# A change to a kernel

A Trainium2 kernel in raw Bass. Each change is traced through the code before it is run; then its result is given, and at the end why.

## The inputs

From the reference program:

~~~python
kernel_name = 'mk_conv_attn_hybrid_d4_conv_nchw512_r4_16571d'
~~~

The reference program's inputs, by name, type and shape:

~~~text
x: float32 [16, 128, 16, 16]
L0_conv_memory: float32 [256, 128]
L1_conv_w1: float32 [384, 128]
L1_conv_b1: float32 [384]
L1_conv_wa: float32 [128, 128]
L1_conv_ba: float32 [128]
L1_conv_wb: float32 [384, 128]
L1_conv_bb: float32 [384]
L1_conv_w2: float32 [128, 128]
L1_conv_b2: float32 [128]
L2_attn_wq: float32 [128, 128]
L2_attn_wk: float32 [128, 128]
L2_attn_wv: float32 [128, 128]
L2_attn_wo: float32 [128, 16]
L2_ffn_gate_w: float32 [16, 128]
L2_ffn_wg: float32 [16, 512, 128]
L2_ffn_wu: float32 [16, 512, 128]
L2_ffn_wd: float32 [16, 128, 512]
L2_ffn_swg: float32 [256, 128]
L2_ffn_swu: float32 [256, 128]
L2_ffn_swd: float32 [128, 256]
L3_attn_w_qkv: float32 [384, 128]
L3_attn_w_out: float32 [128, 128]
L3_ffn_W_router: float32 [128, 8]
L3_ffn_W1: float32 [8, 128, 512]
L3_ffn_b1: float32 [8, 512]
L3_ffn_W2: float32 [8, 512, 128]
L3_ffn_b2: float32 [8, 128]
~~~

## The kernel

This version passes the check below. Parts that the changes do not touch are left out, as marked.

~~~python
from contextlib import ExitStack
import concourse.bass as bass
from concourse import mybir
import numpy as np
F32 = mybir.dt.float32
BF16 = mybir.dt.bfloat16
I32 = mybir.dt.int32
U32 = mybir.dt.uint32
ALU = mybir.AluOpType
ACT = mybir.ActivationFunctionType
AX = mybir.AxisListType
P = 128
C = 128
B, HH, WW = 16, 16, 16
T = HH * WW
NT = B * T // P
MEM = 256
NH, HD = 8, 16
TOPK = 2
SLOTS = 80 * P
ROW = C + 1
BH = B * NH
# ... lines 23 to 27 left out
    def sb(self, name, shape, dt=F32):
        return self.ctx.enter_context(self.nc.sbuf_tensor(name, shape, dt))
    def ps(self, name, shape, dt=F32):
        return self.ctx.enter_context(self.nc.psum_tensor(name, shape, dt))
    def sem(self, name):
        self.sems.append(self.nc.alloc_semaphore(name))
        return self.sems[-1]
# ... lines 35 to 137 left out
        self.both = s.sb(name + "_both", [P, 2, B])
# ... lines 139 to 145 left out
        self.summed = s.sem(name + "_summed")
        self.step = s.sem(name + "_step")
        self.rstd = s.sem(name + "_rstd")
def norm_vector(dve, g, keep, eps=1e-5):
# ... lines 150 to 174 left out
def fill_slots(sp, xs_dram, empty, stored):
    rows = xs_dram.rearrange("(n p) c -> p n c", p=P)
# ... lines 177 to 179 left out
def memory_lookup(nc, top, memory, xs_dram, keep):
    with ExitStack() as ctx:
# ... lines 182 to 189 left out
        row = s.sb("row", [P, 2, 2, C])
# ... lines 191 to 193 left out
        ps_row = [s.ps(f"ps_row{i}", [P, 512]) for i in range(2)]
# ... lines 195 to 208 left out
        added = s.sem("l0_added")
# ... lines 210 to 305 left out
            def add(b, u, early):
                dve.wait_ge(turned, b + 1)
                dve.tensor_tensor(keep.xc[:, b, :], keep.xc[:, b, :], ps_row[u][:, 0:T], ALU.add).then_inc(added, 1)
# ... lines 309 to 323 left out
def gates(nc, top, w1_rows, w1_t, b1, wa_t, ba, wb_t, bb, w2_t, b2, keep):
    with ExitStack() as ctx:
# ... lines 326 to 336 left out
        sums = s.sb("sums", [P, 5, B])
# ... lines 338 to 354 left out
        summed = s.sem("l1_summed")
# ... lines 356 to 393 left out
        def _(dve):
            with dve.Fori(B // 2, B) as b:
                dve.tensor_scalar(pad[:, b, 1:17, 1:17], keep.xc[:, b, :].rearrange("p (h w) -> p h w", w=WW),
                                  keep.rstd2[:, bass.ds(b, 1)], keep.shift2[:, bass.ds(b, 1)], ALU.mult, ALU.add).then_inc(padded_dve, 1)
# ... lines 398 to 402 left out
            for n, src in enumerate((pad[:, :, 1, 1:17], pad[:, :, 16, 1:17], pad[:, :, 1:17, 1], pad[:, :, 1:17, 16])):
                dve.tensor_reduce(edge[:, n, :], src, AX.X, ALU.add).then_inc(summed, 1)
            dve.tensor_reduce(sums[:, STAY, :], inner, AX.XY, ALU.add).then_inc(summed, 1)
            dve.wait_ge(summed, 5)
            dve.tensor_tensor(diff[:, 0, :], edge[:, 0, :], edge[:, 1, :], ALU.subtract).then_inc(summed, 1)
            dve.tensor_tensor(diff[:, 1, :], edge[:, 2, :], edge[:, 3, :], ALU.subtract).then_inc(summed, 1)
            dve.wait_ge(summed, 7)
            for n, (d, op) in enumerate(((0, ALU.add), (0, ALU.subtract), (1, ALU.add), (1, ALU.subtract))):
                dve.tensor_tensor(sums[:, n, :], sums[:, STAY, :], diff[:, d, :], op).then_inc(summed, 1)
# ... lines 412 to 414 left out
            dve.tensor_scalar(bsum[:, 1:2], bsum[:, 0:1], float(T), None, ALU.mult).then_inc(pool_sb, 1)
# ... lines 416 to 426 left out
            dve.tensor_tensor(hat[:], hat[:], peak[:, None, :].to_broadcast([P, 3, B]), ALU.subtract).then_inc(soft, 1)
# ... lines 428 to 434 left out
            dve.tensor_tensor(gate[:], gate[:], peak[:, None, :].to_broadcast([P, 3, B]), ALU.mult).then_inc(soft, 1)
            dve.wait_ge(soft, 10)
            for half, (a, b) in enumerate(((0, 1), (1, 0))):
                rows = slice(64 * half, 64 * half + 64)
                dve.tensor_copy(keep.gate[rows, 0, :], gate[rows, a, :]).then_inc(soft, 1)
                dve.tensor_copy(keep.gate[rows, 1, :], gate[rows, b, :]).then_inc(soft, 1)
            dve.tensor_copy(keep.gate[:, 2, :], gate[:, 2, :]).then_inc(soft, 1)
            dve.tensor_scalar(mixed[:], gate[:, 0, :], b1s[:, 0:1], None, ALU.mult).then_inc(soft, 1)
            for k in (1, 2):
                dve.wait_ge(soft, 15 + k)
                dve.scalar_tensor_tensor(mixed[:], gate[:, k, :], b1s[:, k:k + 1], mixed[:], ALU.mult, ALU.add).then_inc(soft, 1)
# ... lines 446 to 448 left out
        def _(pe):
            pe.wait_ge(w_in, 16 * 8)
            pe.wait_ge(summed, 11)
# ... lines 452 to 464 left out
def shifted_convolution(nc, top, xs_dram, keep):
    with ExitStack() as ctx:
        s = Space(nc, ctx, keep.spent)
        w2g = s.sb("w2g", [P, 2, 3, C])
        both = s.sb("both", [P, 2, 5, C])
# ... lines 470 to 477 left out
        added = s.sem("cv_added")
# ... lines 479 to 487 left out
        def _(dve):
            def gate(b, u, early):
                if not early:
                    dve.wait_ge(joined, b - 1)
                for k in range(3):
                    dve.tensor_scalar(w2g[:, u, k, :], keep.w2t[:], keep.gate[:, k, bass.ds(b, 1)], None,
                                      ALU.mult).then_inc(gated, 1)
            def add(b, u, early):
                dve.wait_ge(shifted, b + 1)
                if not early:
                    dve.wait_ge(turned, b - 1)
                dve.scalar_tensor_tensor(xnew[:, u].rearrange("p a b -> p (a b)"), ps_z[u][:, 0:T],
                                         keep.zbias[:, bass.ds(b, 1)], keep.xc[:, b, :], ALU.add, ALU.add).then_inc(added, 1)
# ... lines 501 to 506 left out
        def _(act):
            def copy(b, u, early):
# ... lines 509 to 511 left out
                act.activation(both[:, u, 0:4, :], ps_both[u][:, 0, :].rearrange("p (a b) -> p a b", b=C), ACT.Copy).then_inc(copied, 1)
                act.activation(both[:, u, 4, :], ps_both[u][:, 1, 0:C], ACT.Copy).then_inc(copied, 1)
            def store(b, u, early):
                act.wait_ge(turned, b + 1)
                act.activation(keep.t[:, bass.ds(2 * b, 2), :], ps_t[u][:, 0:T].rearrange("p (a b) -> p a b", b=C),
                               ACT.Copy).then_inc(stored, 1)
            lagged(act, B, 2, [(6, store), (2, copy)])
        @block.tensor
        def _(pe):
# ... lines 521 to 528 left out
            def shift(b, u, early):
                pe.wait_ge(copied, 2 * b + 2)
                if not early:
                    pe.wait_ge(added, b - 1)
# ... lines 533 to 536 left out
            def turn(b, u, early):
                pe.wait_ge(added, b + 1)
# ... lines 539 to 544 left out
class TokenNorm:
    def __init__(self, s, keep, name, first=0, end=NT, eps=1e-5):
        self.keep, self.first, self.end, self.eps = keep, first, end, eps
# ... lines 548 to 562 left out
    def finish(self, dve):
# ... lines 564 to 567 left out
        dve.scalar_tensor_tensor(shift, self.mv[:, :, 0], -1.0, scale, ALU.mult, ALU.mult).then_inc(self.ready, 1)
def soft_projections(nc, top, wqkv, wo, q_dram, keep):
    NG = 3 * NH
    with ExitStack() as ctx:
# ... lines 572 to 592 left out
        spread = s.sem("r_spread")
# ... lines 594 to 600 left out
        summed = s.sem("r_summed")
# ... lines 602 to 609 left out
        def _(sp):
            sp.dma_start(w[:], wqkv).then_inc(w_in, 16)
            sp.dma_start(wos[:], wo).then_inc(w_in, 16)
            for i in range(4):
                sp.wait_ge(unpacked, 3 * NT // 4 * (i + 1))
                part = slice(i * B * T // 4, (i + 1) * B * T // 4)
                sp.dma_start(q_dram[:, part], q_t[:, part]).then_inc(q_out, 16)
            sp.wait_ge(q_out, 64)
# ... lines 618 to 624 stand in the diff
            for n, (v, pat) in enumerate(((wod[:], [0, HD]), (keep.head8[:], None))):
                more = [pat] if pat else []
                pool.affine_select(out=v, in_=v, compare_op=ALU.is_ge, fill=0.0, base=0,
                                   pattern=[[-HD, NH]] + more, channel_multiplier=1).then_inc(spread, 1)
            pool.wait_ge(spread, 5)
            for n, (v, pat) in enumerate(((wod[:], [0, HD]), (keep.head8[:], None))):
                more = [pat] if pat else []
                pool.affine_select(out=v, in_=v, compare_op=ALU.is_ge, fill=0.0, base=HD - 1,
                                   pattern=[[HD, NH]] + more, channel_multiplier=-1).then_inc(spread, 1)
            def soften(j, u, early):
# ... lines 635 to 637 left out
                pool.tensor_tensor(soft[:, u], ex[:, u], inv[:, u, :, None].to_broadcast([P, NG, HD]), ALU.mult).then_inc(softened, 1)
            lagged(pool, NT, 2, [(6, soften)])
        @block.scalar
        def _(act):
# ... lines 642 to 651 left out
            def unpack(j, u, early):
                act.wait_ge(soft_turned, j + 1)
                act.activation(q_t[:, bass.ds(j * P, P)], ps_t[u][:, 0:P], ACT.Copy).then_inc(unpacked, 1)
                act.activation(keep.k_t[:, bass.ds(j * P, P)], ps_t[u][:, P:2 * P], ACT.Copy).then_inc(unpacked, 1)
                if not early:
                    act.wait_ge(mixed, j - 1)
                act.activation(vt[:, u, :], ps_t[u][:, 2 * P:3 * P], ACT.Copy).then_inc(unpacked, 1)
# ... lines 659 to 662 left out
        def _(dve):
# ... lines 664 to 674 left out
            def centre(j, u, early):
# ... lines 676 to 678 left out
                dve.tensor_tensor(e[:, u], ps_q[u][:, 0:3 * C].rearrange("p (g d) -> p g d", d=HD),
                                  peak[:, u, :, None].to_broadcast([P, NG, HD]), ALU.subtract).then_inc(centred, 1)
            def add_up(j, u, early):
# ... lines 682 to 684 left out
                dve.tensor_reduce(total[:, u, :], ex[:, u], AX.X, ALU.add).then_inc(summed, 1)
            def invert(j, u, early):
                dve.wait_ge(summed, j + 1)
# ... lines 688 to 690 left out
            def v_out(j, u, early):
                dve.wait_ge(mixed, j + 1)
                dve.tensor_copy(keep.vp[:, j, :, 0:HD], ps_v[u][:, 0:C].rearrange("p (h d) -> p h d", d=HD)).then_inc(v_ready, 1)
            norm_of.collect(dve)
            norm_of.finish(dve)
            dve.wait_ge(spread, 7)
            lagged(dve, NT, 2, [(6, add_up), (4, find_peak), (6, invert), (4, centre), (10, v_out), (2, x_out)])
        @block.tensor
        def _(pe):
            def turn(j, u, early):
# ... lines 701 to 703 left out
                pe.transpose(ps_x[u][:, 0:P], xn[:, u, :], keep.ident[:]).then_inc(turned, 1)
# ... lines 705 to 709 left out
            def turn_soft(j, u, early):
# ... lines 711 to 713 left out
                for n in range(3):
                    last = pe.transpose(ps_t[u][:, n * P:(n + 1) * P], soft[:, u, n * NH:(n + 1) * NH, :], keep.ident[:])
# ... lines 716 to 722 left out
            pe.wait_ge(spread, 7)
            lagged(pe, NT, 2, [(9, mix), (7, turn_soft), (3, project), (1, turn)])
QUARTER = 64
GROUP = 4
NGROUP = T // GROUP
PER_Q = QUARTER // GROUP
ZR = 3
QX = 2
# ... lines 731 to 740 stand in the diff
        factor = s.sb("a_factor", [P, T + P])
# ... lines 742 to 749 stand in the diff
        inverse = held[3][:, 8:10, :].rearrange("p a b -> p (a b)")
        share = held[3][:, 6:8, :].rearrange("p a b -> p (a b)")
        ps_row = [s.ps(f"a_ps_row{i}", [P, 2, 512]) for i in range(2)]
        ps_back = [s.ps(f"a_ps_back{i}", [P, 512]) for i in range(2)]
# ... lines 754 to 761 left out
        score_held = s.sem("a_score_held")
# ... lines 763 to 767 left out
        peaked = s.sem("a_peaked")
        centred = s.sem("a_centred")
        exped = s.sem("a_exped")
        back_turned = s.sem("a_back_turned")
# ... lines 772 to 777 stand in the diff
        counted = s.sem("a_counted")
        block = ctx.enter_context(nc.Block())
        place = [[0], [1], [2, 3], [0, 1]]
        chunks = [1, 1, 2, 2]
        units = [(None, 0, b, (0,)) for b in range(B)]
        for i in range(PER_Q):
            units += [(i, 1, b, (0,)) for b in range(B) if 14 * b // B == i]
            units += [(i, 2, b, (0, 1)) for b in range(B // 2) if 1 + 3 * b // 2 == i]
        for i in range(PER_Q):
            units += [(PER_Q + i, 2, b, (0, 1)) for b in range(B // 2, B) if 3 * (b - B // 2) // 2 == i]
            units += [(PER_Q + i, 3, b, (0,)) for b in range(B) if 3 + 11 * b // B == i]
        for i in range(PER_Q):
            units += [(2 * PER_Q + i, 3, b, (1,)) for b in range(B) if 3 + 11 * b // B == i]
        U = len(units)
        assert U == 5 * B
        items = [(n, k) for n in range(U) for k in units[n][3]]
        item_no = {item: no for no, item in enumerate(items)}
        def by_dve(n):
            return units[n][0] is None or units[n][0] < PER_Q
        dve_units = sum(by_dve(n) for n in range(U))
        def wait_spread(eng, n):
            if by_dve(n):
                eng.wait_ge(qx_dve, n + 1)
            else:
                eng.wait_ge(qx_pool, n - dve_units + 1)
        def units_at(g):
            return [n for n in range(U) if units[n][0] == g]
        def items_before(q):
            return sum(units[n][0] is None or units[n][0] < PER_Q * q for n, _ in items)
        def score_buffer(no):
            return ps_score if no >= items_before(2) or no % 2 == 0 else ps_row[0][:, 1]
        def spread(eng, n, done):
            if n >= QX:
                eng.wait_ge(scored, item_no[n - QX, units[n - QX][3][-1]] + 1)
            eng.wait_ge(q_loaded[n % 4], 16 * (n // 4 + 1))
            eng.tensor_tensor(qx[:, n % QX], q_in[:, n % 4, :, None].to_broadcast([P, QUARTER, NH]),
                              keep.head8[:, None, :].to_broadcast([P, QUARTER, NH]), ALU.mult).then_inc(done, 1)
        back_no = {}
        for g in range(NGROUP):
            for k in range(chunks[g // PER_Q]):
                back_no[g, k] = len(back_no)
        def before(no):
            return (no + 1) // 2, no // 2
        def sums_at(g):
            q, i = divmod(g, PER_Q)
# ... lines 823 to 828 stand in the diff
            def score(n, k):
                _, q, b, _ = units[n]
                no = item_no[n, k]
                wait_spread(pe, n)
                if no >= items_before(2):
                    pe.wait_ge(score_held, no)
                elif no >= 2:
                    pe.wait_ge(score_held, no - 1)
                pe.matmul(score_buffer(no)[:], keep.k_t[:, (2 * b + k) * P:(2 * b + k + 1) * P],
                          qx[:, n % QX], start=True, stop=True).then_inc(scored, 1)
            def turn_rows(g):
                q = g // PER_Q
                pe.wait_ge(score_held, items_before(q))
                if g >= 2:
                    pe.wait_ge(scanned, GROUP * (g - 1))
# ... lines 844 to 851 stand in the diff
                pe.wait_ge(exped, g + 1)
                for k in range(chunks[q]):
                    no = back_no[g, k]
                    if no >= 2:
                        a, d = before(no - 1)
                        if no % 2 == 0:
                            pe.wait_ge(back_act, a)
                        else:
                            pe.wait_ge(back_dve, d)
                    for i in range(GROUP):
                        last = pe.transpose(ps_back[no % 2][:, i * P:(i + 1) * P],
                                            z[:, g % ZR, i, k * P:(k + 1) * P], keep.ident[:])
                    last.then_inc(back_turned, 1)
            def weigh(q, m):
                n = PAIRS * q + m
                if m == 0:
# ... lines 868 to 887 stand in the diff
            for g in range(NGROUP):
                beside = [(n, k) for n in units_at(g) for k in units[n][3]]
                if g + 1 < NGROUP:
                    turn_rows(g + 1)
                for q, m in sums_at(g):
                    weigh(q, m)
                for item in beside[:2]:
# ... lines 895 to 905 stand in the diff
                _, q, b, _ = units[n]
                no = item_no[n, k]
# ... lines 908 to 915 stand in the diff
                    no = back_no[g, k]
                    if no % 2 == 0:
# ... lines 918 to 926 stand in the diff
                act.activation(z[:, g % ZR, :, 0:wide], z[:, g % ZR, :, 0:wide], ACT.Exp, scale=10.0).then_inc(exped, 1)
            for k in range(2):
                act.wait_ge(share_ready, k + 1)
                act.activation(factor[:, T * k:T + P * k], share[:, P:] if k else steps, ACT.Exp, scale=10.0).then_inc(factor_ready, 1)
            for n in range(B):
                hold(n, 0)
# ... lines 933 to 944 stand in the diff
                g, i = divmod(r, GROUP)
                nk = chunks[g // PER_Q]
                if i == 0:
# ... lines 948 to 954 left out
                at = i * nk * P
                dve.scalar_tensor_tensor(y[:, r % (YR * GROUP), 1:r + 2], y[:, (r - 1) % (YR * GROUP), 0:r + 1], 1.0,
                                         ps_row[g % 2][:, at // 512, at % 512:at % 512 + r + 1],
                                         ALU.add, ALU.mult).then_inc(scanned, 1)
            def top(g):
                at = g % YR * GROUP
                dve.wait_ge(scanned, GROUP * (g + 1))
                dve.tensor_reduce(peak[:, g % 2, :], y[:, at:at + GROUP, 1:GROUP * (g + 1) + 1],
                                  AX.X, ALU.max).then_inc(peaked, 1)
            def back(g):
                q = g // PER_Q
                for k in range(chunks[q]):
                    no = back_no[g, k]
                    if no % 2 == 1:
# ... lines 969 to 987 stand in the diff
                    return
                dve.wait_ge(added, PAIRS * q + m + 1)
                for b in (2 * m, 2 * m + 1):
# ... lines 991 to 998 left out
            for k in range(2):
                dve.tensor_scalar(share if k else steps, inverse, place_of[:, k:k + 1], 1.0, ALU.mult, ALU.min).then_inc(share_ready, 1)
            for n in range(B):
                spread(dve, n, qx_dve)
            for n in units_at(0):
                spread(dve, n, qx_dve)
            for g in range(NGROUP):
                for i in range(GROUP):
                    scan(GROUP * g + i)
# ... lines 1008 to 1028 left out
        def _(sp):
            for n in range(U):
                _, q, b, _ = units[n]
                if n >= 4:
                    wait_spread(sp, n - 4)
                at = T * b + QUARTER * q
                sp.dma_start(q_in[:, n % 4, :], q_dram[:, at:at + QUARTER]).then_inc(q_loaded[n % 4], 16)
        @block.gpsimd
        def _(pool):
            def centre(g):
                wide = GROUP * (g + 1)
                at = g % YR * GROUP
                pool.wait_ge(peaked, g + 1)
                if g >= ZR:
                    pool.wait_ge(back_turned, back_no[g - ZR, chunks[(g - ZR) // PER_Q] - 1] + 1)
                pool.tensor_tensor(z[:, g % ZR, :, 0:wide], y[:, at:at + GROUP, 1:wide + 1],
                                   peak[:, g % 2, :, None].to_broadcast([P, GROUP, wide]), ALU.subtract).then_inc(centred, 1)
            def add(q, m):
                n = PAIRS * q + m
                rows = slice(QUARTER * (q % 2), QUARTER * (q % 2) + QUARTER)
                pool.wait_ge(centred, centres)
                pool.wait_ge(qx_pool, expanded)
# ... lines 1051 to 1057 stand in the diff
            pool.wait_ge(cleared, 1)
            pool.memset(y[:, :, 0], 0.0).then_inc(cleared, 1)
            pool.memset(z[:].rearrange("p a b c -> p (a b c)"), 0.0).then_inc(cleared, 1)
            pool.wait_ge(cleared, 3)
            for g in range(NGROUP):
                for n in units_at(g + 1):
                    if not by_dve(n):
                        spread(pool, n, qx_pool)
                centre(g)
                centres = g + 1
                expanded = sum(not by_dve(n) and units[n][0] <= g + 1 for n in range(U))
                for q, m in (sums_at(g - 1) if g else []):
                    add(q, m)
                    pool.wait_ge(added, PAIRS * q + m + 1)
            for q, m in last_sums:
                add(q, m)
                pool.wait_ge(added, PAIRS * q + m + 1)
LOT = 4
HID = 512
KC = HID // P
XR = 8
# ... lines 1079 to 1092 left out
def load_experts(sp, m, up, down, b1=None, b2=None):
    half = m.n // 2
    for lot in range(2):
        part = slice(lot * half, (lot + 1) * half)
# ... lines 1097 to 1099 left out
    if b1 is not None:
        sp.dma_start(m.b1[:], b1).then_inc(m.down_in, 16)
        sp.dma_start(m.b2[:], b2[None, :, :].to_broadcast([P, m.n, C])).then_inc(m.down_in, 16)
def route(nc, top, m, router, loads, xn, keep):
    E, N = m.n, NT * m.n
    name = m.name
    with ExitStack() as ctx:
        s = Space(nc, ctx, keep.spent)
        def sb(what, shape, dt=F32):
            return s.sb(f"{name}_{what}", shape, dt)
        def sem(what):
            return s.sem(f"{name}_{what}")
# ... lines 1112 to 1116 left out
        both = sb("both", [P, NT, E])
# ... lines 1118 to 1120 left out
        at = sb("at", [P, NT])
        inv = sb("inv", [P, NT])
        idx = sb("idx", [P, NT])
        slot_f = sb("slot_f", [P, NT, TOPK])
        order_i = sb("order_i", [P, E], I32)
        order = sb("order", [P, E])
# ... lines 1127 to 1132 stand in the diff
        end = [sb(f"end{i}", [P, E]) for i in range(2)]
        first = sb("first", [P, E])
        passed = sb("passed", [P, m.tiles, E])
        of_f = sb("of_f", [P, m.tiles])
# ... lines 1137 to 1140 left out
        ps_all = s.ps(f"{name}_ps_all", [P, 512])
        w_in, const, numbered, copied = sem("w_in"), sem("const"), sem("numbered"), sem("copied")
        normed, turned, xt_ready, logits, lg_ready = (sem(x) for x in ("normed", "turned", "xt_ready", "logits", "lg_ready"))
        step, exped, ranked = sem("step"), sem("exped"), sem("ranked")
# ... lines 1145 to 1147 left out
            sp.dma_start(w[:], router).then_inc(w_in, 16)
            loads(sp)
        @block.gpsimd
        def _(pool):
# ... lines 1152 to 1160 stand in the diff
            pool.tensor_copy(number[:], number_i[:]).then_inc(const, 1)
            def copy(n, u, early):
                pool.wait_ge(normed, LOT * (n + 1))
                pool.tensor_copy(xn[1][:, bass.ds(LOT * n, LOT), 0:C], xn[0][:, bass.ds(LOT * n, LOT), 0:C]).then_inc(copied, 1)
# ... lines 1165 to 1176 left out
        def _(pe):
            def turn(n):
# ... lines 1179 to 1181 left out
                for i in range(LOT):
                    last = pe.transpose(ps_x[n % 2][:, i * P:(i + 1) * P], xn[0][:, LOT * n + i, 0:C], keep.ident[:])
# ... lines 1184 to 1191 left out
            pe.wait_ge(w_in, 16)
            for n in range(NT // LOT):
                turn(n)
                if n:
# ... lines 1196 to 1204 stand in the diff
                dve.wait_ge(turned, n + 1)
                if not early:
                    dve.wait_ge(logits, n - 1)
                dve.tensor_copy(xt[:, u].rearrange("p a b -> p (a b)"), ps_x[u][:]).then_inc(xt_ready, 1)
            def logits_out(n, u, early):
                dve.wait_ge(logits, n + 1)
                dve.tensor_copy(lg[:, bass.ds(LOT * n, LOT), :],
                                ps_l[u][:, 0:LOT * E].rearrange("p (a b) -> p a b", b=E)).then_inc(lg_ready, 1)
            norm_of.collect(dve)
# ... lines 1214 to 1220 stand in the diff
                done[0] += 1
                dve.wait_ge(step, done[0])
            def over(v):
                return v[:, :, None].to_broadcast([P, NT, E])
            orders = order[:, None, :].to_broadcast([P, NT, E])
            then(dve.tensor_reduce(at[:], lg[:], AX.X, ALU.max))
            then(dve.tensor_tensor(lg[:], lg[:], over(at), ALU.subtract))
            dve.wait_ge(exped, 1)
            then(dve.tensor_reduce(at[:], lg[:], AX.X, ALU.add))
            then(dve.reciprocal(inv[:], at[:]))
            then(dve.tensor_tensor(lg[:], lg[:], over(inv), ALU.mult))
            for k in range(TOPK):
                then(dve.tensor_reduce(m.weight[:, k, :], lg[:], AX.X, ALU.max))
                then(dve.tensor_tensor(tmp[:], lg[:], over(m.weight[:, k, :]), ALU.is_equal))
                then(dve.tensor_tensor(low[:], tmp[:], orders, ALU.mult))
                then(dve.tensor_reduce(idx[:], low[:], AX.X, ALU.min))
                then(dve.tensor_tensor(pick[k][:], orders, over(idx), ALU.is_equal))
                if k == 0:
                    then(dve.scalar_tensor_tensor(lg[:], pick[0][:], -4.0, lg[:], ALU.mult, ALU.add))
            dve.tensor_tensor(both[:], pick[0][:], pick[1][:], ALU.add).then_inc(ranked, 1)
# ... lines 1241 to 1244 left out
            dve.wait_ge(ranked, 3)
# ... lines 1246 to 1276 left out
def dispatch(nc, top, m, xs_dram, xn, shared, keep):
    with ExitStack() as ctx:
        s = Space(nc, ctx, keep.spent)
        sent = [s.sem(f"{m.name}_sent{i}") for i in range(4)]
        if shared is not None:
# ... lines 1282 to 1295 left out
            w_in, staged, turned, xt_ready, upped, silued, multiplied, h_turned, ht_ready, downed, added = (
# ... lines 1297 to 1315 left out
        def _(act):
            def stage(j, u, early):
                if not early:
                    act.wait_ge(turned, j - 1)
                act.activation(xs[:, u, :], xn[0][:, j, 0:C], ACT.Copy).then_inc(staged, 1)
# ... lines 1321 to 1325 left out
            def h_out(j, u, early):
# ... lines 1327 to 1329 left out
                act.activation(ht[:, u], ps_h[u][:, 0:H].rearrange("p (a b) -> p a b", b=P), ACT.Copy).then_inc(ht_ready, 1)
            lagged(act, NT, 2, [(0, stage), (4, silu), (6, h_out)])
        @block.vector
        def _(dve):
# ... lines 1334 to 1338 left out
            def multiply(j, u, early):
# ... lines 1340 to 1342 left out
                dve.tensor_tensor(hid[:, u, :], act_g[:, u, :], ps_u[u][:, H:2 * H], ALU.mult).then_inc(multiplied, 1)
            def add(j, u, early):
                dve.wait_ge(downed, j + 1)
                dve.tensor_tensor(keep.t[:, j, :], keep.t[:, j, :], ps_y[u][:, 0:C], ALU.add).then_inc(added, 1)
            lagged(dve, NT, 2, [(2, x_out), (4, multiply), (8, add)])
        @block.tensor
        def _(pe):
            def turn(j, u, early):
# ... lines 1351 to 1353 left out
                pe.transpose(ps_x[u][:, 0:P], xs[:, u, :], keep.ident[:]).then_inc(turned, 1)
# ... lines 1355 to 1366 left out
            def down_(j, u, early):
                pe.wait_ge(ht_ready, j + 1)
                if not early:
                    pe.wait_ge(added, j - 1)
# ... lines 1371 to 1377 left out
def experts(nc, top, m, xs_dram, ys_dram, keep):
    name, M = m.name, m.tiles
    with ExitStack() as ctx:
# ... lines 1381 to 1417 left out
        def _(pool):
# ... lines 1419 to 1423 left out
            def place(j, u, early):
# ... lines 1425 to 1437 left out
        def _(pe):
            def turn(j, u, early):
# ... lines 1440 to 1442 left out
                pe.transpose(ps_x[u % 2][:, 0:P], xin[:, u, 0:C], keep.ident[:]).then_inc(turned, 1)
# ... lines 1444 to 1464 left out
        def _(act):
            def place(j, u, early):
# ... lines 1467 to 1481 left out
        def _(dve):
# ... lines 1483 to 1487 left out
            def place(j, u, early):
# ... lines 1489 to 1516 left out
def fetch(sp, ys_dram, y, n, done):
    rows = ys_dram[0:TOPK * B * T, :].rearrange("(k n i p) c -> n k p i c", k=TOPK, i=LOT, p=P)
    for k in range(TOPK):
        sp.dma_start(y[:, :, k, :], rows[n, k]).then_inc(done[k], 16)
def combine(nc, top, m, ys_dram, keep, tiles=NT, out=None):
    name = m.name
    with ExitStack() as ctx:
# ... lines 1524 to 1526 left out
        added = s.sem(f"{name}_added")
# ... lines 1528 to 1608 left out
def causal_attention(nc, top, wqk, wv, wout, m, ys_dram, keep):
    with ExitStack() as ctx:
# ... lines 1611 to 1634 left out
        (w_in, const, normed, turned, xt_ready, qk_done, v_done, qk_out, v_out, kx_ready, scored, peaked, centred,
         exped, e_turned, back_act, back_dve, weighed, inverted, o_ready, o_turned, ot_ready, y_done, added) = (
            s.sem("c_" + x) for x in ("w_in", "const", "normed", "turned", "xt_ready", "qk_done", "v_done", "qk_out",
# ... lines 1638 to 1641 left out
        rows = s.sb("c_rows", [P, 2, LOT, TOPK, C])
# ... lines 1643 to 1661 left out
        def _(pool):
            pool.tensor_copy(ident_b[:], keep.ident[:]).then_inc(const, 1)
            pool.memset(mask[:].rearrange("p a b -> p (a b)"), 0.0).then_inc(const, 1)
            pool.memset(vx[:].rearrange("p a b c d -> p (a b c d)"), 1.0).then_inc(const, 1)
            pool.wait_ge(const, 3)
            pool.affine_select(out=mask[:, 0, :].rearrange("p (a b) -> p a b", b=P), in_=mask[:, 0, :].rearrange("p (a b) -> p a b", b=P),
                               compare_op=ALU.is_ge, fill=-1e30, base=0, pattern=[[0, 4], [-1, P]],
                               channel_multiplier=1).then_inc(const, 1)
            pool.affine_select(out=mask[:, 1, :].rearrange("p (a b) -> p a b", b=T), in_=mask[:, 1, :].rearrange("p (a b) -> p a b", b=T),
                               compare_op=ALU.is_ge, fill=-1e30, base=P, pattern=[[0, 2], [-1, T]],
                               channel_multiplier=1).then_inc(const, 1)
            def spread(b, i, u, early):
# ... lines 1674 to 1676 left out
                pool.tensor_tensor(kx[:, u], k_[:, u, None, :].to_broadcast([P, NH, T]),
                                   keep.head8[:, :, None].to_broadcast([P, NH, T]), ALU.mult).then_inc(kx_ready, 1)
            timetable(pool, [(4, False, spread)])
        @block.scalar
        def _(act):
# ... lines 1682 to 1690 left out
            def qk(b, i, u, early):
# ... lines 1692 to 1695 left out
                act.activation(q[:, u, :], ps_qk[:, 0:T], ACT.Copy).then_inc(qk_out, 1)
                act.activation(k_[:, u, :], ps_qk[:, T:2 * T], ACT.Copy).then_inc(qk_out, 1)
            def exp(b, i, u, early):
                act.wait_ge(centred, UN * b + i + 1)
                act.activation(e[:, i % 3, :], e[:, i % 3, :], ACT.Exp, scale=float(HD) ** -0.5).then_inc(exped, 1)
            def back(b, i, u, early):
                if i % 2 == 0:
# ... lines 1703 to 1707 left out
                    act.activation(pt[:, 0, :], ps_t[0][:], ACT.Copy).then_inc(back_act, 1)
            def ot_out(b, i, u, early):
                act.wait_ge(o_turned, b + 1)
                if not early:
                    act.wait_ge(y_done, b - 1)
                act.activation(ot[:, u].rearrange("p a b -> p (a b)"), ps_x[:, 0:T], ACT.Copy).then_inc(ot_ready, 1)
# ... lines 1714 to 1720 left out
        def _(dve):
# ... lines 1722 to 1726 left out
            def v(b, i, u, early):
# ... lines 1728 to 1730 left out
                dve.tensor_copy(vx[:, u].rearrange("p a b c -> p (a b) c")[:, :, 0:HD],
                                ps_v[:, 0:2 * C].rearrange("p (a d) -> p a d", d=HD)).then_inc(v_out, 1)
            def centre(b, i, u, early):
# ... lines 1734 to 1741 left out
                dve.tensor_tensor(e[:, i % 3, :].rearrange("p (h s) -> p h s", s=keys), sc,
                                  peak[:, i % 2, 0:heads, None].to_broadcast([P, heads, keys]), ALU.subtract).then_inc(centred, 1)
            def back(b, i, u, early):
                if i % 2 == 1:
# ... lines 1746 to 1748 left out
                    dve.tensor_copy(pt[:, 1, :], ps_t[1][:]).then_inc(back_dve, 1)
            def o_norm(b, i, u, early):
                sums = ps_o[:, 0:2 * NH * (HD + 1)].rearrange("p (g d) -> p g d", d=HD + 1)
                dve.wait_ge(weighed, UN * b + UN)
                dve.reciprocal(inv[:, u, :], sums[:, :, HD]).then_inc(inverted, 1)
                dve.wait_ge(inverted, b + 1)
                if not early:
                    dve.wait_ge(o_turned, b - 1)
                dve.tensor_tensor(on[:, u], sums[:, :, 0:HD], inv[:, u, :, None].to_broadcast([P, 2 * NH, HD]), ALU.mult).then_inc(o_ready, 1)
            def add(b, i, u, early):
                tiles = keep.t[:, bass.ds(2 * b, 2), :]
                dve.wait_ge(y_done, b + 1)
                dve.tensor_tensor(tiles, tiles, ps_v[:, 0:2 * C].rearrange("p (a b) -> p a b", b=C), ALU.add).then_inc(added, 1)
                dve.wait_ge(added, b + 1)
                for h in range(2):
                    dve.bn_stats(keep.tbn[:, 2 * b + h, :], keep.t[:, 2 * b + h, :]).then_inc(counted, 1)
            def take_late(b, i, u, early):
                n = UN * b + i if isinstance(b, int) else LATE
                if n < LATE:
                    j = EARLY + n
                    for k in range(TOPK):
# ... lines 1770 to 1772 left out
                        dve.scalar_tensor_tensor(keep.t[:, j, :], rows[:, n // LOT % 2, n % LOT, k, :], m.weight[:, k, j:j + 1],
                                                 keep.t[:, j, :], ALU.mult, ALU.add).then_inc(taken, 1)
# ... lines 1775 to 1784 left out
            dve.wait_ge(const, 5)
# ... lines 1786 to 1788 left out
        def _(pe):
# ... lines 1790 to 1799 left out
            def project(b, i, u, early):
# ... lines 1801 to 1804 left out
                if not isinstance(b, int) or b >= 3:
                    pe.wait_ge(added, b - 2)
# ... lines 1807 to 1822 left out
            def turn_e(b, i, u, early):
                pe.wait_ge(exped, UN * b + i + 1)
                if not early or UN * b + i >= 2:
                    pe.wait_ge(back_act if i % 2 == 0 else back_dve, 3 * b + i // 2)
# ... lines 1827 to 1829 left out
            def weigh(b, i, u, early):
                tile, h0, heads, keys = unit(i)
                pe.wait_ge(back_act if i % 2 == 0 else back_dve, 3 * b + i // 2 + 1)
                if i == 0 and (not isinstance(b, int) or b):
                    pe.wait_ge(o_ready, b)
                chunks = keys // P
                for n in range(heads):
                    h = h0 + n
                    at = (tile * NH + h) * (HD + 1)
# ... lines 1839 to 1842 left out
            def turn_o(b, i, u, early):
# ... lines 1844 to 1849 left out
                last.then_inc(o_turned, 1)
            def project_o(b, i, u, early):
                pe.wait_ge(ot_ready, b + 1)
                pe.wait_ge(v_out, least(b, 3))
                if not isinstance(b, int) or b:
                    pe.wait_ge(added, b)
# ... lines 1856 to 1859 left out
            pe.wait_ge(const, 5)
# ... lines 1861 to 1864 left out
def hybrid(nc, a, out):
    q_dram = nc.dram_tensor("q_scratch", [P, B * T], F32, kind="Internal").ap()
    xs_drams = [nc.dram_tensor(f"xs_scratch{i}", [SLOTS, ROW], F32, kind="Internal").ap() for i in range(2)]
    ys_dram = nc.dram_tensor("ys_scratch", [TOPK * B * T + SLOTS, C], F32, kind="Internal").ap()
    with ExitStack() as ctx:
        keep = Keep()
# ... lines 1871 to 1877 stand in the diff
        keep.tscale = s.sb("tscale", [P, NT])
        keep.tshift = s.sb("tshift", [P, NT])
        keep.head8 = s.sb("head8", [P, NH])
        with ExitStack() as conv:
            s = Space(nc, conv, keep.spent)
# ... lines 1883 to 1888 stand in the diff
                s.sb(x, [P, B]) for x in ("rstd", "shift", "rstd2", "shift2"))
            keep.pad = s.sb("pad", [P, B, HH + 2, WW + 2])
            keep.w1s = s.sb("w1s", [P, 5, C])
# ... lines 1892 to 1894 left out
            prepare_and_first_norm(nc, s, a["x"], a["memory"], keep)
            memory_lookup(nc, s, a["memory"], xs_drams[0], keep)
            gates(nc, s, a["w1"], a["w1_t"], a["b1"], a["wa_t"], a["ba"], a["wb_t"], a["bb"], a["w2_t"], a["b2"], keep)
            shifted_convolution(nc, s, xs_drams[1], keep)
# ... lines 1899 to 1905 stand in the diff
        def expert_layer(name, xs_dram, n, swiglu, router, loads, shared, finish):
            with ExitStack() as layer:
                own = Space(nc, layer, keep.spent)
                m = Moe(own, name, n, swiglu)
                with ExitStack() as rows:
                    space = Space(nc, rows, keep.spent)
# ... lines 1912 to 1959 left out
~~~

## The check

Each version is built for the chip and then run in the instruction-level simulator with its race detector on. The run must end, and the outputs must be finite and agree with the reference within bounds. A version can fail by a data race, a semaphore race, a deadlock, NaN or inf, wrong values, a read of memory that it has not written, or a refusal by the build. The simulator fills memory that was never written with NaN and refuses most reads of bytes that still belong to an earlier tile.

## Change 1, to the kernel above

~~~diff
--- before.py
+++ after.py
@@ -618,7 +618,7 @@
         @block.gpsimd
         def _(pool):
             pool.memset(keep.head8[:], 1.0).then_inc(spread, 1)
-            pool.memset(keep.vp[:], 1.0).then_inc(spread, 1)
+            pool.memset(keep.vp_flat[:], 1.0).then_inc(spread, 1)
             pool.wait_ge(w_in, 32)
             pool.tensor_copy(wod[:], wos[:, None, :].to_broadcast([P, NH, HD])).then_inc(spread, 1)
             pool.wait_ge(spread, 3)
@@ -731,10 +731,14 @@
 PAIRS = B // 2
 YR = 2
 FAR = -30000.0
+SUM_ROWS = 32
+HEADS = P // SUM_ROWS
+SETS = 2 * NH // HEADS
 def rosa_attention(nc, top, q_dram, keep):
     with ExitStack() as ctx:
         s = Space(nc, ctx, keep.spent)
         held = [s.sb(f"a_held{i}", [P, QUARTER, BH]) for i in range(4)]
+        lines = [h[:].rearrange("p a b -> p (a b)").rearrange("p (g b r) -> p g b r", b=BH, r=GROUP) for h in held]
         qx = s.sb("a_qx", [P, QX, QUARTER, NH])
         q_in = s.sb("a_q_in", [P, 4, QUARTER])
         y = s.sb("a_y", [P, YR * GROUP, T + 1])
@@ -742,8 +746,9 @@
         z = s.sb("a_z", [P, ZR, GROUP, T])
         peak = s.sb("a_peak", [P, 2, GROUP])
         place_of = s.sb("a_place_of", [P, 2])
+        os = s.sb("a_os", [P, SETS, QUARTER])
         inv = s.sb("a_inv", [P, 2, 2, NH])
-        o = s.sb("a_o", [P, 2, 2, NH, HD])
+        o = s.sb("a_o", [P, 2, NH, HD])
         iota_i = held[3][:, 0:2, :].rearrange("p a b -> p (a b)").bitcast(I32)
         column_i = held[3][:, 2, 0:2].bitcast(I32)
         steps = held[3][:, 4:6, :].rearrange("p a b -> p (a b)")
@@ -772,6 +777,8 @@
         back_act = s.sem("a_back_act")
         back_dve = s.sem("a_back_dve")
         summed = s.sem("a_summed")
+        drained = s.sem("a_drained")
+        o_turned = s.sem("a_o_turned")
         inverted = s.sem("a_inverted")
         scaled = s.sem("a_scaled")
         added = s.sem("a_added")
@@ -823,6 +830,8 @@
             return [(q - 1, i - 2)] if q >= 1 and 2 <= i < 2 + PAIRS else []
         def sum_buffer(q, m):
             return ps_score if q >= 2 and m % 2 else ps_o
+        def turn_buffer(q, m):
+            return ps_back[m % 2] if q == 3 else sum_buffer(q, m)
         last_sums = [(3, m) for m in range(PAIRS)]
         @block.tensor
         def _(pe):
@@ -844,8 +853,8 @@
                 for i in range(GROUP):
                     for k in range(chunks[q]):
                         at = (i * chunks[q] + k) * P
-                        last = pe.transpose(ps_row[g % 2][:, at // 512, at % 512:at % 512 + P],
-                                            held[place[q][k]][:, GROUP * g % QUARTER + i, :], keep.ident[:])
+                        row = lines[place[q][k]][:, g % PER_Q, :, i] if q == 3 else held[place[q][k]][:, GROUP * g % QUARTER + i, :]
+                        last = pe.transpose(ps_row[g % 2][:, at // 512, at % 512:at % 512 + P], row, keep.ident[:])
                 last.then_inc(row_turned, 1)
             def turn_back(g):
                 q = g // PER_Q
@@ -868,20 +877,35 @@
                     a, d = before(back_no[PER_Q * q + PER_Q - 1, chunks[q] - 1] + 1)
                     pe.wait_ge(back_act, a)
                     pe.wait_ge(back_dve, d)
-                if q >= 2:
+                if q == 3 and m >= 2:
+                    pe.wait_ge(drained, n - 1)
+                elif n > 2 * PAIRS:
                     pe.wait_ge(scaled, n - 1)
                 elif n:
                     pe.wait_ge(scaled, n)
                 ps_sum = sum_buffer(q, m)
-                rows = slice(QUARTER * (q % 2), QUARTER * (q % 2) + QUARTER)
                 for i in range(2):
                     b = 2 * m + i
-                    for h in range(NH):
-                        at = (NH * i + h) * (HD + 1)
+                    for set_of in range(NH // HEADS):
+                        at = (NH // HEADS * i + set_of) * QUARTER
                         for k in range(chunks[q]):
-                            last = pe.matmul(ps_sum[rows, at:at + HD + 1], held[place[q][k]][:, :, NH * b + h],
-                                             keep.vp[:, 2 * b + k, h, :], start=(k == 0), stop=(k == chunks[q] - 1))
+                            for j in range(HEADS):
+                                h = HEADS * set_of + j
+                                head = ((2 * b + k) * NH + h) * (HD + 1)
+                                last = pe.matmul(ps_sum[SUM_ROWS * j:SUM_ROWS * (j + 1), at:at + QUARTER],
+                                                 keep.vp_flat[:, head:head + SUM_ROWS],
+                                                 lines[place[q][k]][:, :, NH * b + h, :], start=(k == 0), stop=(k == chunks[q] - 1))
                 last.then_inc(summed, 1)
+            def turn_sums(q, m):
+                n = PAIRS * q + m
+                rows = slice(QUARTER * (q % 2), QUARTER * (q % 2) + QUARTER)
+                pe.wait_ge(drained, n + 1)
+                if q == 3 and m >= 2:
+                    pe.wait_ge(scaled, n - 1)
+                for i in range(SETS):
+                    last = pe.matmul(turn_buffer(q, m)[rows, i * P:(i + 1) * P], os[:, i, :], keep.ident[:],
+                                     start=True, stop=True)
+                last.then_inc(o_turned, 1)
             for n in range(B):
                 score(n, 0)
             turn_rows(0)
@@ -895,11 +919,16 @@
                     score(*item)
                 if g >= 1:
                     turn_back(g - 1)
+                for q, m in sums_at(g):
+                    turn_sums(q, m)
                 for item in beside[2:]:
                     score(*item)
             turn_back(NGROUP - 1)
             for q, m in last_sums:
                 weigh(q, m)
+                if m:
+                    turn_sums(q, m - 1)
+            turn_sums(3, PAIRS - 1)
         @block.scalar
         def _(act):
             def hold(n, k):
@@ -908,8 +937,13 @@
                 act.wait_ge(scored, no + 1)
                 if q == 3:
                     act.wait_ge(summed, PAIRS * k + b // 2 + 1)
-                act.activation(held[place[q][k]][:, :, NH * b:NH * b + NH],
-                               score_buffer(no)[:].rearrange("p (t h) -> p t h", h=NH), ACT.Copy).then_inc(score_held, 1)
+                if q == 3:
+                    act.activation(lines[place[q][k]][:, :, NH * b:NH * b + NH, :],
+                                   score_buffer(no)[:].rearrange("p (g r h) -> p g h r", h=NH, r=GROUP),
+                                   ACT.Copy).then_inc(score_held, 1)
+                else:
+                    act.activation(held[place[q][k]][:, :, NH * b:NH * b + NH],
+                                   score_buffer(no)[:].rearrange("p (t h) -> p t h", h=NH), ACT.Copy).then_inc(score_held, 1)
             def back(g):
                 q = g // PER_Q
                 for k in range(chunks[q]):
@@ -918,9 +952,16 @@
                         act.wait_ge(back_turned, no + 1)
                         for i in range(GROUP):
                             r = GROUP * g + i
-                            done = act.activation(held[place[q][k]][:, r % QUARTER, :], ps_back[0][:, i * P:(i + 1) * P],
+                            done = act.activation(lines[place[q][k]][:, g % PER_Q, :, i], ps_back[0][:, i * P:(i + 1) * P],
                                                   ACT.Copy, scale=factor[:, P * k + r:P * k + r + 1])
                         done.then_inc(back_act, 1)
+            def drain(q, m):
+                act.wait_ge(summed, PAIRS * q + m + 1)
+                if PAIRS * q + m:
+                    act.wait_ge(o_turned, PAIRS * q + m)
+                act.activation(os[:],
+                               sum_buffer(q, m)[:, 0:SETS * QUARTER].rearrange("p (n t) -> p n t", t=QUARTER),
+                               ACT.Copy).then_inc(drained, 1)
             def exp(g):
                 act.wait_ge(centred, g + 1)
                 wide = GROUP * (g + 1)
@@ -933,12 +974,16 @@
             for g in range(NGROUP):
                 if g >= 2:
                     back(g - 2)
+                for q, m in sums_at(g):
+                    drain(q, m)
                 for n in units_at(g):
                     for k in units[n][3]:
                         hold(n, k)
                 exp(g)
             back(NGROUP - 2)
             back(NGROUP - 1)
+            for q, m in last_sums:
+                drain(q, m)
         @block.vector
         def _(dve):
             def scan(r):
@@ -969,19 +1014,19 @@
                         dve.wait_ge(back_turned, no + 1)
                         r = GROUP * g
                         dve.wait_ge(factor_ready, 2)
-                        dve.tensor_tensor(held[place[q][k]][:, r % QUARTER:r % QUARTER + GROUP, :],
-                                          ps_back[1][:].rearrange("p (a b) -> p a b", b=P),
-                                          factor[:, P * k + r:P * k + r + GROUP, None].to_broadcast([P, GROUP, P]), ALU.mult).then_inc(back_dve, 1)
+                        dve.tensor_tensor(lines[place[q][k]][:, g % PER_Q],
+                                          ps_back[1][:].rearrange("p (r b) -> p b r", r=GROUP),
+                                          factor[:, None, P * k + r:P * k + r + GROUP].to_broadcast([P, BH, GROUP]), ALU.mult).then_inc(back_dve, 1)
             def scale(q, m):
                 n = PAIRS * q + m
                 rows = slice(QUARTER * (q % 2), QUARTER * (q % 2) + QUARTER)
-                sums = sum_buffer(q, m)[rows, 0:2 * NH * (HD + 1)].rearrange("p (i h d) -> p i h d", i=2, d=HD + 1)
-                dve.wait_ge(summed, n + 1)
+                sums = turn_buffer(q, m)[rows, :].rearrange("p (i h d) -> p i h d", i=2, d=SUM_ROWS)
+                dve.wait_ge(o_turned, n + 1)
                 dve.reciprocal(inv[rows, n % 2], sums[:, :, :, HD]).then_inc(inverted, 1)
                 dve.wait_ge(inverted, n + 1)
-                if n >= 2:
-                    dve.wait_ge(added, n - 1)
-                dve.tensor_tensor(o[rows, n % 2], sums[:, :, :, 0:HD],
+                if n:
+                    dve.wait_ge(added, n)
+                dve.tensor_tensor(o[rows], sums[:, :, :, 0:HD],
                                   inv[rows, n % 2, :, :, None].to_broadcast([QUARTER, 2, NH, HD]), ALU.mult).then_inc(scaled, 1)
             def count(q, m):
                 if q % 2 == 0:
@@ -1051,7 +1096,7 @@
                 pool.wait_ge(scaled, n + 1)
                 j = 4 * m + q // 2
                 at = keep.t[rows, j:j + 3:2, :].rearrange("p i (h d) -> p i h d", d=HD)
-                pool.tensor_tensor(at, at, o[rows, n % 2], ALU.add).then_inc(added, 1)
+                pool.tensor_tensor(at, at, o[rows], ALU.add).then_inc(added, 1)
             pool.iota(iota_i, pattern=[[1, T]], base=1, channel_multiplier=0).then_inc(iota_ready, 1)
             pool.iota(column_i, pattern=[[P, 2]], base=0, channel_multiplier=1).then_inc(iota_ready, 1)
             pool.memset(y[:].rearrange("p a b -> p (a b)"), FAR).then_inc(cleared, 1)
@@ -1127,6 +1172,7 @@
         number_i = sb("number_i", [P, m.tiles], I32)
         number = sb("number", [P, m.tiles])
         before = sb("before", [P, P])
+        ones = sb("ones", [P, P])
         count = sb("count", [P, E])
         whole_i = sb("whole_i", [P, E], I32)
         whole = sb("whole", [P, E])
@@ -1152,9 +1198,10 @@
             for k in range(TOPK):
                 pool.iota(xn[k][:, :, C].bitcast(I32), pattern=[[P, NT]], base=k * B * T, channel_multiplier=1).then_inc(numbered, 1)
             pool.memset(before[:], 1.0).then_inc(const, 1)
+            pool.memset(ones[:], 1.0).then_inc(const, 1)
             pool.iota(order_i[:], pattern=[[1, E]], base=-64, channel_multiplier=0).then_inc(const, 1)
             pool.iota(number_i[:], pattern=[[1, m.tiles]], base=0, channel_multiplier=0).then_inc(const, 1)
-            pool.wait_ge(const, 3)
+            pool.wait_ge(const, 4)
             pool.affine_select(out=before[:], in_=before[:], compare_op=ALU.is_gt, fill=0.0, base=0,
                                pattern=[[1, P]], channel_multiplier=-1).then_inc(const, 1)
             pool.tensor_copy(order[:], order_i[:]).then_inc(const, 1)
@@ -1196,9 +1243,9 @@
                     project(n - 1)
             project(NT // LOT - 1)
             pe.wait_ge(ranked, 1)
-            pe.wait_ge(const, 6)
+            pe.wait_ge(const, 7)
             pe.matmul(ps_in[:, 0:N], before[:], both[:].rearrange("p a b -> p (a b)"), start=True, stop=True).then_inc(ranked, 1)
-            pe.matmul(ps_all[:, 0:N], keep.ones[:], both[:].rearrange("p a b -> p (a b)"), start=True, stop=True).then_inc(ranked, 1)
+            pe.matmul(ps_all[:, 0:N], ones[:], both[:].rearrange("p a b -> p (a b)"), start=True, stop=True).then_inc(ranked, 1)
         @block.vector
         def _(dve):
             def x_out(n, u, early):
@@ -1214,7 +1261,7 @@
             norm_of.finish(dve)
             lagged(dve, NT // LOT, 2, [(0, x_out), (1, logits_out)])
             dve.wait_ge(lg_ready, NT // LOT)
-            dve.wait_ge(const, 6)
+            dve.wait_ge(const, 7)
             done = [0]
             def then(ins):
                 ins.then_inc(step, 1)
@@ -1871,7 +1918,6 @@
         keep.spent = []
         s = Space(nc, ctx, keep.spent)
         keep.ident = s.sb("ident", [P, P])
-        keep.ones = s.sb("ones", [P, P])
         keep.waited = s.sem("waited")
         keep.t = s.sb("tokens", [P, NT, C])
         keep.tbn = s.sb("tbn", [P, NT, 6])
@@ -1883,6 +1929,7 @@
             keep.xc = s.sb("xc", [P, B, T])
             keep.empty = s.sb("empty", [P, SLOTS // P, ROW])
             keep.group4 = s.sb("group4", [P, P])
+            keep.ones = s.sb("ones", [P, P])
             keep.bn = s.sb("bn", [P, B, 6])
             keep.mem_t = s.sb("mem_t", [P, MEM])
             keep.rstd, keep.shift, keep.rstd2, keep.shift2 = (
@@ -1899,7 +1946,8 @@
         with ExitStack() as attention:
             s = Space(nc, attention, keep.spent)
             keep.k_t = s.sb("k_t", [P, B * T])
-            keep.vp = s.sb("vp", [P, NT, NH, HD + 1])
+            keep.vp_flat = s.sb("vp", [P, NT * NH * (HD + 1) + SUM_ROWS])
+            keep.vp = keep.vp_flat[:, 0:NT * NH * (HD + 1)].rearrange("p (j h d) -> p j h d", h=NH, d=HD + 1)
             soft_projections(nc, s, a["r_qkv"], a["r_wo"], q_dram, keep)
             rosa_attention(nc, s, q_dram, keep)
         reuse_semaphores(nc, keep.spent)
~~~

### Trace

1. Hunks in order.
- soft_projections: the memset of `keep.vp` becomes one of `keep.vp_flat`.
- Constants: SUM_ROWS = 32, HEADS = 4, SETS = 4. `lines` is a (g b r) view of the four held tiles.
- `os` [128,4,64] is added, and `o` loses its double buffer.
- Semaphores `drained` and `o_turned` are added, with a `turn_buffer` helper.
- turn_rows reads `lines` when q == 3.
- weigh swaps its operands (32-column stationary, outputs at partitions 32j) and has new waits.
- turn_sums is new on PE, after turn_back in the loop and interleaved in the tail.
- ACT: hold and back write `lines`; drain is new, before the holds.
- DVE: back writes `lines`; scale reads the turned sums, waits o_turned, and waits `added` n instead of n-1.
- Pool: add reads `o[rows]`.
- route: a local `ones` with its own memset; const thresholds 3 to 4 and 6 to 7.
- hybrid: `keep.ones` moves into the conv scope; `vp` becomes a view of `vp_flat` with 32 extra columns.

2. vp_flat bounds. `head = ((2 * b + k) * NH + h) * (HD + 1)` peaks at 255*17 = 4335, and +32 is 4367. The allocation is 32*8*17+32 = 4384. The memset covers all of it, so columns 17..31 of each slice hold the next head or 1.0, all finite. No unwritten read here.

3. Is the `lines` layout the same bytes group by group? A group of four rows is 512 contiguous elements in both views. back(g) overwrites exactly group g%16. The q == 3 hold writes `lines[...][:, :, NH*b:NH*b+NH, :]`, the elements that weigh reads for batch b, and it waits `summed` at PAIRS*k + b//2 + 1. That wait closes the overwrite.

4. The sum arithmetic. Column (2*i+set)*64 + t at partition 32j+d holds head 4*set+j. turn_sums gives out[t, slice*128 + 32j + d], so the view `(i h d)` with d=32 has h = 4*set+j, and column HD holds the denominator. Values are right. In each quadrant the k=0 and k=1 matmuls of one set finish before the next set's start=True. The Trainium skill's PSUM page says that start clears bits but not data over bank × quadrant, so earlier sets survive. Output at 32j with 32 columns is a legal column tile.

5. Buffer reuse. weigh n for n up to 16 waits `scaled` n, so scale(n-1) has read the bank. For n = 18, ps_o was last used by n = 16, and scaled 17 covers it. In q = 3, n = 26 waits drained 25, and the turn goes to ps_back, freed at m == 0 by the back_act and back_dve waits. `os` is rewritten after o_turned n. All ordered.

6. Single `o`: is the stricter wait compatible with every queue's order? In scale: `if n: dve.wait_ge(added, n)`. Thus scale(n) needs add(n-1), whereas before it needed add(n-2). Pool's iteration g runs `spread` for units_at(g+1), then centre(g), then the adds of sums_at(g-1). So with weigh n at PE iteration g, add(n-2) lies in Pool iteration g-1, behind the spreads for units_at(g). PE iteration g runs turn_rows(g+1), weigh n, and only then `for item in beside[:2]`.
The chain is: weigh n waits scaled n, i.e. scale(n-1), which waits added n-1, i.e. add(n-2), which sits behind the spreads for units_at(g). A spread waits `scored` for unit n-QX, with QX = 2. Three units at one g would make the third spread wait for the first unit of the same g, which PE scores only after weigh.

7. Counts of units_at(16+i), from the comprehensions. Quarter 2, b = 8..15, gives i = 0,1,3,4,6,7,9,10. Quarter 3, b = 0..15, gives i = 3,3,4,5,5,6,7,7,8,9,9,10,11,11,12,13.
- i = 3 (g = 19): three units. sums_at(19) is (0,1), n = 1. weigh(1) waits scaled 1, that is scale(0), where `if n` skips the added wait. No cycle.
- i = 4, 5 and 6: two units each. Their spreads wait on earlier iterations only.
- i = 7 (g = 23): (2, b=13) since 3*5//2 = 7; (3,6) since 3+66//16 = 7; (3,7) since 3+77//16 = 7. Three units, none by_dve since 23 >= 16.

8. Following g = 23 with values. sums_at(23): q = 1, i = 7, gives (0,5), n = 5.
- PE iteration 23: weigh(0,5) takes `elif n: pe.wait_ge(scaled, n)`, so scaled >= 5, so scale(0,4) must finish.
- DVE scale(0,4): `dve.wait_ge(added, n)` with n = 4, so add(0,3) must finish.
- Pool: (0,3) is sums_at(21), so it is issued in Pool iteration 22, after the spreads for units_at(23).
- The third of those spreads waits `scored` for item_no of unit (2,13), last chunk k = 1, plus 1.
- PE scores both chunks of (2,13) as beside[:2] of iteration 23, behind weigh(0,5).
The circle closes: PE weigh → DVE scale(4) → Pool add(3) → Pool spread → PE score behind weigh. Each queue is in order, as the skill states for these engines, and none of the three waits can be met otherwise.

9. Could the unseen DVE lines break the circle? No: the wait is inside scale itself, wherever it is called, and add(3) has one place on Pool. Before the change scale(4) waited added 3, i.e. add(0,2), in Pool iteration 21, whose spreads are units_at(22): two units waiting on iteration 21's scores. That explains why the stricter wait matters.

10. Remaining places. route: const increments grow by one for the `ones` memset, and the visible waits 3→4 and 6→7 match. `ones` is written before the const 7 wait on PE. `keep.ones` in the conv scope is not used by the printed later matmul. The ends of the attention tail order cleanly: weigh(3,1), turn_sums(3,0), weigh(3,2) waiting drained 25.

11. Weighing: layout, values and bank reuse hold. The one fault is the circular wait at g = 23, which depends on counts and not timing, so it is met on every schedule. The forecast is a hang at that point, before outputs exist.

Verdict before the run: it deadlocks (chance of passing: 4 in 100).

### Result

The version deadlocked.

~~~text
DeadlockException: Deadlock detected!
simulate(): machine quiescent with 43 timeline(s) still parked — deadlock:
  core 0 I-3378: parked on SemWait { wait: SyncWait { sync_type: semaphore, id: 210, ant_name: Some("a_scaled"), wait_mode: sem_ge_imm, wait_value: Some(5), wait_reg: None }, receive_overhead_ns: 29 }
  core 0 I-5363: parked on SemWait { wait: SyncWait { sync_type: semaphore, id: 201, ant_name: Some("a_centred"), wait_mode: sem_ge_imm, wait_value: Some(23), wait_reg: None }, receive_overhead_ns: 8 }
  core 0 I-6265: parked on SemWait { wait: SyncWait { sync_type: semaphore, id: 211, ant_name: Some("a_added"), wait_mode: sem_ge_imm, wait_value: Some(4), wait_reg: None }, receive_overhead_ns: 7 }
[cut]
~~~

## Trying a fix

Steps 6 to 8 found this circle. `a_scaled` 5 is PE's wait in weigh(0,5), `a_added` 4 is DVE's in scale(0,4), and `a_centred` 23 is ACT's exp(22) behind blocked Pool. The message is cut there. Adding before spreading frees scale; g = 25 needs it too.

~~~diff
--- before.py
+++ after.py
@@ -1106,4 +1106,7 @@
             pool.wait_ge(cleared, 3)
             for g in range(NGROUP):
+                for q, m in (sums_at(g - 1) if g else []):
+                    add(q, m)
+                    pool.wait_ge(added, PAIRS * q + m + 1)
                 for n in units_at(g + 1):
                     if not by_dve(n):
@@ -1112,7 +1115,4 @@
                 centres = g + 1
                 expanded = sum(not by_dve(n) and units[n][0] <= g + 1 for n in range(U))
-                for q, m in (sums_at(g - 1) if g else []):
-                    add(q, m)
-                    pool.wait_ge(added, PAIRS * q + m + 1)
             for q, m in last_sums:
                 add(q, m)
~~~

Pool now issues add(0,3) before the spreads for g = 23, so scale(0,4) and weigh(0,5) can finish; g = 25 closes likewise. The previous iteration's `centres` and `expanded` still count all earlier Pool work. Space is unchanged. The new risk is that centre(g) follows an add whose scale call is left out, though it likely needs no centre(g). Quarters 2 and 3, with two chunks, have not yet run. Chance of passing: 82 in 100.

The patched version passed the check.

The pass confirms that the circle is gone at g = 23 and g = 25, with both chunks of quarters 2 and 3 run; the patched version was not run on a chip. The patch cures the fault and keeps the single `o`. Its price is a changed order: Pool's spreads and `centre(g)` now stand behind the completed adds of `sums_at(g - 1)`. The forecast's view of the unseen `scale` call was a guess, which the pass bears out.

## Why change 1 failed

The rule comes from the code and the Trainium skill's PSUM page: the queues of the Vector, Scalar and Pool engines are in order, and TensorE's matmuls start and complete in program order, so waits that form a circle through queue order cannot be met on any schedule. Before the change the double-buffered `o` let `scale(0,4)` wait only for `add(0,2)`, which Pool issues in iteration 21. A chip would hang too, since its queues keep the same order.

The trace in hindsight. The verdict was right. Steps 7 and 8 decided it: the counts recompute, with three units at g = 19, 23 and 25, and g = 23 is the first of these where `scale` of n-1 carries the `added` wait. Step 9 holds wherever the unseen DVE lines call `scale`. The layout and buffer claims of steps 2 to 5 lie partly beyond the hang. The failing run could not show them; the patched version ran those lines to the end with outputs within bounds.

To carry over. When a wait is tightened, as when a double buffer becomes single, place the producer of the awaited increment on its in-order queue and follow what stands ahead of it. Where the work per trip varies, check every kind of trip, those with the most units first.
